# Causal masking of the diagonal score strips in the row-maximum pass moved from TensorE to a fused add-and-max on VectorE

A Trainium2 kernel in raw Bass, reviewed for correctness before it was run.

## The reference

~~~python
import numpy as np
import jax
import jax.numpy as jnp
def _softmax(x, axis=-1):
    return jax.nn.softmax(x, axis=axis)
def _gelu(x):
    return jax.nn.gelu(x, approximate=True)
def _silu(x):
    return jax.nn.silu(x)
def _sigmoid(x):
    return jax.nn.sigmoid(x)
def _layernorm(x, axis=-1, eps=1e-05):
    m = jnp.mean(x, axis=axis, keepdims=True)
    v = jnp.var(x, axis=axis, keepdims=True)
    return (x - m) / jnp.sqrt(v + eps)
def _scatter_add(tgt, idx, src, axis=0):
    return tgt.at[idx].add(src)
def _segment_sum(src, seg, n):
    return jax.ops.segment_sum(src, seg, n)
kernel_name = 'mk_prb_d1_jaxref_r8_7c9216'
def setup_inputs(seed: int=0):
    np.random.seed(seed)
    _w = jnp.asarray
    def _L0_attn_setup():
        import jax, jax.numpy as jnp
        import numpy as np
        B, S, E, H = (2, 256, 256, 16)
        D = E // H
        ROPE_BASE = 10000.0
        def rotate_half(x):
            x1 = x[..., ::2]
            x2 = x[..., 1::2]
            return jnp.stack((-x2, x1), axis=-1).reshape(x.shape[:-1] + (x.shape[-1],))
        def rope_cos_sin(seq_len, head_dim, start_pos=0):
            inv_freq = 1.0 / ROPE_BASE ** (jnp.arange(0, head_dim, 2, dtype=jnp.float32) / head_dim)
            positions = jnp.arange(start_pos, start_pos + seq_len, dtype=jnp.float32)
            freqs = jnp.outer(positions, inv_freq)
            emb = jnp.concatenate([freqs, freqs], axis=-1)
            return (emb[None, None].astype(jnp.float32), emb)
        key = jax.random.key(seed)
        k1, k2, k3 = jax.random.split(key, 3)
        x = jax.random.normal(k1, (B, S, E), dtype=jnp.float32)
        Wqkv = jax.random.normal(k2, (3 * E, E), dtype=jnp.float32) * E ** (-0.5)
        Wout = jax.random.normal(k3, (E, E), dtype=jnp.float32) * E ** (-0.5)
        return {'x': x, 'Wqkv': Wqkv, 'Wout': Wout}
    _L0_attn_in = _L0_attn_setup()
    def _L0_ffn_setup():
        import jax, jax.numpy as jnp
        import numpy as np
        B, S, DIM = (4, 64, 256)
        E, INTER = (32, 128)
        G, TOPK_G, TOPK = (8, 4, 6)
        ROUTE_SCALE = 2.5
        SHARED_INTER = 2 * INTER
        def _gate(xf, gate_w):
            scores = jax.nn.sigmoid(xf @ gate_w.T)
            gs = scores.reshape(-1, G, E // G)
            group_scores = gs.max(axis=-1)
            _, gidx = jax.lax.top_k(group_scores, TOPK_G)
            gmask = jnp.any(jnp.arange(G)[None, None, :] == gidx[:, :, None], axis=1)
            masked = jnp.where(gmask[:, :, None], gs, -jnp.inf).reshape(-1, E)
            _, idx = jax.lax.top_k(masked, TOPK)
            w = jnp.take_along_axis(scores, idx, axis=1)
            w = w / jnp.sum(w, axis=-1, keepdims=True) * ROUTE_SCALE
            return (w, idx)
        key = jax.random.key(seed)
        ks = jax.random.split(key, 8)
        sd = 0.02
        return {'x': jax.random.normal(ks[0], (B, S, DIM), jnp.float32), 'gate_w': jax.random.normal(ks[1], (E, DIM), jnp.float32) * sd, 'w11': jax.random.normal(ks[2], (E, INTER, DIM), jnp.float32) * sd, 'w33': jax.random.normal(ks[3], (E, INTER, DIM), jnp.float32) * sd, 'w22': jax.random.normal(ks[4], (E, DIM, INTER), jnp.float32) * sd, 'sw1': jax.random.normal(ks[5], (SHARED_INTER, DIM), jnp.float32) * sd, 'sw2': jax.random.normal(ks[6], (DIM, SHARED_INTER), jnp.float32) * sd, 'sw3': jax.random.normal(ks[7], (SHARED_INTER, DIM), jnp.float32) * sd}
    _L0_ffn_in = _L0_ffn_setup()
    _d = {'L0_attn_x': _L0_attn_in['x'], 'L0_attn_Wqkv': _L0_attn_in['Wqkv'], 'L0_attn_Wout': _L0_attn_in['Wout'], 'L0_ffn_gate_w': _L0_ffn_in['gate_w'], 'L0_ffn_w11': _L0_ffn_in['w11'], 'L0_ffn_w33': _L0_ffn_in['w33'], 'L0_ffn_w22': _L0_ffn_in['w22'], 'L0_ffn_sw1': _L0_ffn_in['sw1'], 'L0_ffn_sw2': _L0_ffn_in['sw2'], 'L0_ffn_sw3': _L0_ffn_in['sw3']}
    _x0 = _d['L0_attn_x']
    _d['L0_attn_x'] = jax.random.normal(jax.random.fold_in(jax.random.key(seed), 1), (1, 2048, 256), dtype=_x0.dtype)
    del _x0
    return _d
def reference(L0_attn_x, L0_attn_Wqkv, L0_attn_Wout, L0_ffn_gate_w, L0_ffn_w11, L0_ffn_w33, L0_ffn_w22, L0_ffn_sw1, L0_ffn_sw2, L0_ffn_sw3):
    def _L0_attn_ref(x, Wqkv, Wout):
        import jax, jax.numpy as jnp
        import numpy as np
        B, S, E, H = (2, 256, 256, 16)
        D = E // H
        ROPE_BASE = 10000.0
        def rotate_half(x):
            x1 = x[..., ::2]
            x2 = x[..., 1::2]
            return jnp.stack((-x2, x1), axis=-1).reshape(x.shape[:-1] + (x.shape[-1],))
        def rope_cos_sin(seq_len, head_dim, start_pos=0):
            inv_freq = 1.0 / ROPE_BASE ** (jnp.arange(0, head_dim, 2, dtype=jnp.float32) / head_dim)
            positions = jnp.arange(start_pos, start_pos + seq_len, dtype=jnp.float32)
            freqs = jnp.outer(positions, inv_freq)
            emb = jnp.concatenate([freqs, freqs], axis=-1)
            return (emb[None, None].astype(jnp.float32), emb)
        batch, seq_len, emb = x.shape
        scale = D ** (-0.5)
        qkv = x @ Wqkv.T
        qkv = qkv.reshape(batch, seq_len, 3, H, D)
        qkv = jnp.transpose(qkv, (2, 0, 3, 1, 4))
        q, k, v = (qkv[0], qkv[1], qkv[2])
        inv_freq = 1.0 / ROPE_BASE ** (jnp.arange(0, D, 2, dtype=jnp.float32) / D)
        positions = jnp.arange(seq_len, dtype=jnp.float32)
        freqs = jnp.outer(positions, inv_freq)
        emb_ang = jnp.concatenate([freqs, freqs], axis=-1)
        cos = jnp.cos(emb_ang)[None, None]
        sin = jnp.sin(emb_ang)[None, None]
        q = q * cos + rotate_half(q) * sin
        k = k * cos + rotate_half(k) * sin
        scores = jnp.einsum('bhqd,bhkd->bhqk', q, k) * scale
        causal = jnp.arange(seq_len)[None, :] > jnp.arange(seq_len)[:, None]
        scores = jnp.where(causal[None, None], -jnp.inf, scores)
        attn = jax.nn.softmax(scores, axis=-1)
        out = jnp.einsum('bhqk,bhkd->bhqd', attn, v)
        out = jnp.transpose(out, (0, 2, 1, 3)).reshape(batch, seq_len, emb)
        return out @ Wout.T
    def _L0_ffn_ref(x, gate_w, w11, w33, w22, sw1, sw2, sw3):
        import jax, jax.numpy as jnp
        import numpy as np
        B, S, DIM = (4, 64, 256)
        E, INTER = (32, 128)
        G, TOPK_G, TOPK = (8, 4, 6)
        ROUTE_SCALE = 2.5
        SHARED_INTER = 2 * INTER
        def _gate(xf, gate_w):
            scores = jax.nn.sigmoid(xf @ gate_w.T)
            gs = scores.reshape(-1, G, E // G)
            group_scores = gs.max(axis=-1)
            _, gidx = jax.lax.top_k(group_scores, TOPK_G)
            gmask = jnp.any(jnp.arange(G)[None, None, :] == gidx[:, :, None], axis=1)
            masked = jnp.where(gmask[:, :, None], gs, -jnp.inf).reshape(-1, E)
            _, idx = jax.lax.top_k(masked, TOPK)
            w = jnp.take_along_axis(scores, idx, axis=1)
            w = w / jnp.sum(w, axis=-1, keepdims=True) * ROUTE_SCALE
            return (w, idx)
        xf = x.reshape(-1, DIM)
        T = xf.shape[0]
        w, idx = _gate(xf, gate_w)
        c = jnp.zeros((T, E), xf.dtype).at[jnp.arange(T)[:, None], idx].add(w)
        g = jnp.einsum('td,eid->tei', xf, w11)
        u = jnp.einsum('td,eid->tei', xf, w33)
        act = jax.nn.silu(g) * u
        y = jnp.einsum('tei,te,edi->td', act, c, w22)
        shared = jax.nn.silu(xf @ sw1.T) * (xf @ sw3.T) @ sw2.T
        return (y + shared).reshape(x.shape)
    x = L0_attn_x
    xn = _layernorm(x, axis=-1)
    x = x + _L0_attn_ref(xn, L0_attn_Wqkv, L0_attn_Wout) + _L0_ffn_ref(xn, L0_ffn_gate_w, L0_ffn_w11, L0_ffn_w33, L0_ffn_w22, L0_ffn_sw1, L0_ffn_sw2, L0_ffn_sw3)
    return x
_drawn_inputs = setup_inputs
def setup_inputs(seed=0):
    import zlib
    import numpy as np
    out = dict(_drawn_inputs(seed))
    spreads = {}
    factors = {'L0_ffn_gate_w': 5.798,
     'L0_ffn_w11': 5.267,
     'L0_ffn_w33': 5.205,
     'L0_ffn_w22': 5.219,
     'L0_ffn_sw1': 3.82,
     'L0_ffn_sw2': 3.806,
     'L0_ffn_sw3': 3.792}
    for name, (base, spread) in spreads.items():
        noise = np.random.default_rng([zlib.crc32(name.encode()), seed]).standard_normal(out[name].shape)
        drawn = base * np.exp(spread * noise) if base else spread * noise
        out[name] = jnp.asarray(drawn.astype(out[name].dtype))
    for name, factor in factors.items():
        out[name] = (out[name] * factor).astype(out[name].dtype)
    return out
~~~

## The kernel before

This version passed the check below.

Parts that the change does not touch are left out, as marked.

~~~python
from contextlib import ExitStack
import numpy as np
import concourse.bass as bass
from concourse import mybir
ALU = mybir.AluOpType
ACT = mybir.ActivationFunctionType
AX = mybir.AxisListType
F32 = mybir.dt.float32
BF16 = mybir.dt.bfloat16
I32 = mybir.dt.int32
U32 = mybir.dt.uint32
F16 = mybir.dt.float16
P = 128
T = 2048
NT = T // P
D = 256
DC = D // P
H = 16
DH = D // H
HG = 4
NG = H // HG
GW = HG * DH
E = 32
INTER = 128
G = 8
EG = E // G
TOPK_G = 4
TOPK = 6
ROUTE_SCALE = 2.5
EPS = 1e-5
SLOT_TILES = T * TOPK // P + E
SLOTS = SLOT_TILES * P
ATTN_SCALE = DH ** -0.5
TERMS = 6
KQ = TERMS * DH
KM = KQ + 3
CH = 512
NCH = T // CH
TPC = CH // P
QT4 = NT // 4
NB = 4
FT = 4
XR = 8
HOT = 4
XW = D + E
AHEAD = 4
TOKENS_FROM, TOKENS_TO = 8, 50
EXPERTS_AT = (1, NCH - 1)
PROJECT_FROM = 146
VW = 32
MASKED = -1e30
SATURATED = 16.6355
GONE = -1e30
SENTINEL = 1e38
PICKED = 2e38
C_QK, C_V, C_G, C_U, C_L = 0, 2 * D, 3 * D, 4 * D, 5 * D
C_END = C_L + E
EARLY, LATE = slice(0, QT4), slice(QT4, NT)
SPLIT = 3
SLOT_TERM = ((0, 0, 1, 1, 0, 2), (0, 1, 0, 1, 2, 0))
COLS = 2 * D // P
STORES = 2 * TERMS * 2
ROUTE_PIECES, SLOT_PIECES = 13, 14
# ... lines 64 to 78 left out
def whole_order():
# ... lines 80 to 104 left out
    at = 0
    def some(everything=False):
        nonlocal at
        at += 1
# ... lines 109 to 173 left out
def layer(nc, x, wqkvT, sw1T, sw3T, gateT, sw2T, woutT, wexp, cos, sin, out):
    xn_dram = nc.dram_tensor("normed_rows", [T, XW], F32, kind="Internal").ap()
    term_rows = nc.dram_tensor("term_rows", [2, H, TERMS, DH, T], BF16, kind="Internal").ap()
    yg_dram = nc.dram_tensor("expert_rows", [SLOTS, D], F32, kind="Internal").ap()
    opening, early, late = whole_order()
    order = opening + early + late
    A_AT, D_AT = places(order, for_scalar), places(order, for_vector)
    A_BANK = banks_in_turn(order)
    PV_AT = places(order, lambda step: step[0] == "pv")
    OE_AT = places(order, lambda step: step[0] == "oe")
    MC_AT = places(order, lambda step: step[0] == "mc")
    with ExitStack() as ctx:
        def sb(name, shape, dt=F32):
            return ctx.enter_context(nc.sbuf_tensor(name, shape, dt))
        def sem(name):
            return ctx.enter_context(nc.semaphore(name))
        d_ring = [ctx.enter_context(nc.psum_tensor(f"vector_banks{i}", [P, 2, 512], F32)) for i in range(2)]
        bank = [d_ring[0][:, 0, :], d_ring[0][:, 1, :], d_ring[1][:, 0, :], d_ring[1][:, 1, :]]
        bank += [ctx.enter_context(nc.psum_tensor(f"bank{i}", [P, 512], F32)) for i in range(4, 8)]
# ... lines 193 to 211 left out
        QW = HG * T // 2
        EARLY_WORDS = 15360
# ... lines 214 to 229 left out
        ident = sb("ident", [P, P])
        identb = sb("identb", [P, P], BF16)
        wcat = before_probs([P, DC, C_END])
        wout = sb("wout", [P, DC, D])
# ... lines 234 to 271 left out
        triu = sb("triu", [P, P], BF16)
        onesb = sb("onesb", [P, P], BF16)
        ones_e = routing([P, E])
        cnt = routing([P, E], I32)
        pad = routing([P, E])
        ends = sb("ends", [P, E])
        tile_at = sb("tile_at", [P, 1])
        tile_i = sb("tile_i", [P, 1], I32)
        owner = sb("owner", [P, 1])
        owner_cmp = routing([P, E])
        owner_row = sb("owner_row", [1, P], I32)
        ends_row = sb("ends_row", [1, E], I32)
        slot = sb("slot", [P, NT, 8])
        slot_i = sb("slot_i", [P, NT, TOPK], U32)
        tok_i = sb("tok_i", [P, SLOT_TILES], U32)
        slot_w = sb("slot_w", [P, SLOT_TILES])
        tok_sum = sb("tok_sum", [P, SLOT_TILES])
        QK = turned[:, :].bitcast(BF16)
        def q_turned(rows, j, q0, w):
            return QK[rows, j * T + q0:j * T + q0 + w]
        def k_turned(par, rows, j, k0, w):
            at = (1 + par) * HG * T + j * T + k0
            return QK[rows, at:at + w]
        def term_bank(t, kind):
            at = 7 if kind else {NT - 2: 5, NT - 1: 4}.get(t, 0)
            return bank[at][:, 0:SPLIT * P].bitcast(BF16).rearrange("p (n a w) -> p n a w", a=2, w=P)
        V4 = sb("V4", [P, NT, HG, VW])
        more_probs = first_words[:, 0:2 * 2 * CH]
        PT = [half[:, i * 2 * CH:(i + 1) * 2 * CH].rearrange("p (h q) -> p h q", q=CH)
              for half, i in ((probs, 0), (probs, 1), (probs, 2), (probs, 3), (more_probs, 0), (more_probs, 1))]
        mask_q = sb("mask_q", [P, P], BF16)
        mask_k = sb("mask_k", [P, P], BF16)
        mpart = sb("mpart", [P, TPC, HG, NCH])
        mneg = sb("mneg", [P, TPC * HG])
        mrem = sb("mrem", [P, TPC * HG])
        mcat = sb("mcat", [P, TPC * HG, 3], BF16)
        oT = sb("oT", [P, CH])
        rden = sb("rden", [P, TPC, HG])
        wt = xn_all[:, 0:NB * 3, :].rearrange("p (b a) d -> p b (a d)", b=NB)
        wt_flat = xn_all[:, 0:NB * 3, :].rearrange("p a d -> p (a d)")
        xg = ffn([P, XR, XW])
        otT = [ffn([P, DC, P]) for b in range(2)]
        xgT = [ffn_probs([P, DC, P]) for b in range(2)]
        eth = [ffn_probs([P, INTER]) for b in range(2)]
        em = [ffn_probs([P, INTER]) for b in range(2)]
        eh = [ffn_probs([P, INTER]) for b in range(2)]
        ehT = [ffn_probs([P, P]) for b in range(2)]
        ysb = [ffn_probs([P, FT, D]) for b in range(2)]
        names = """x_in w_in tables_in w2_in xn_stored ident_made counts_made
            var_ready root_ready scales_ready xn_ready qk_ready xT_psum xT_ready proj_done rope_done proj_read act_ready hm_ready hT_psum hT_ready
            shared_done shared_added terms_made terms_turned terms_read terms_stored ones_made ones_in
            sig_exp pick_ready counted counts_read ranked ranks_read owner_ready owner_psum owner_row_ready plan_ready slots_ready
            routed weights_stored hot_made tok_ready slot_w_made
            vector_bank_full vector_bank_read scalar_bank_full scalar_bank_read
            v4_ready mcat_ready pv_done o_read
            exp_x_psum exp_x_ready gu_done gate_ready exp_h_ready exp_hT_psum exp_hT_ready y_done y_read weights_in written""".split()
        s = {n: sem(n) for n in names}
        rows_in = [sem(f"rows_in{b}") for b in range(XR)]
        q_in = [sem(f"q_in{c}") for c in range(NCH)]
        k_in = [[sem(f"k_in{b}_{c}") for c in range(NCH)] for b in range(2)]
        y_stored = [sem(f"y_stored{b}") for b in range(2)]
# ... lines 333 to 335 left out
        def _(sp):
# ... lines 337 to 349 left out
            sp.wait_ge(s["ident_made"], 1)
            sp.dma_start(QK[KQ:KM, HG * T:2 * HG * T].rearrange("p (a n) -> p a n", n=P),
                         onesb[0:KM - KQ, :].unsqueeze(1).to_broadcast([KM - KQ, HG * T // P, P])).then_inc(s["ones_made"], 16)
            def load_terms(kind, g, c):
                at, arrived = (0, q_in[c]) if kind == 0 else ((1 + parity(g)) * HG * T, k_in[parity(g)][c])
                sp.dma_start(QK[0:KQ, at:at + HG * T].rearrange("p (h q) -> p h q", q=T)[:, :, c * CH:(c + 1) * CH],
                             term_rows[kind, g * HG:(g + 1) * HG, :, :, c * CH:(c + 1) * CH].rearrange("h s d t -> (s d) h t")
                             ).then_inc(arrived, 16)
            def store_weights(quarter):
# ... lines 359 to 361 left out
            def used(g, c):
                sp.wait_ge(s["scalar_bank_full"], A_AT["st", g, c, TPC * (c + 1) - 1, HG - 1] + 1)
            for quarter in range(4):
                sp.wait_ge(s["xn_ready"], QT4 * (quarter + 1))
# ... lines 366 to 370 left out
                for kind in range(2):
                    for place, n in enumerate(SLOT_TERM[kind]):
                        for half in range(2):
                            sp.dma_start(term_rows[kind, half * H // 2:(half + 1) * H // 2, place, :, quarter * CH:(quarter + 1) * CH],
                                         staged[quarter % 2][:, n, 2 * kind + half, :]).then_inc(s["terms_stored"], 16)
                sp.wait_ge(s["terms_stored"], 16 * STORES * (quarter + 1))
                for kind in range(2):
                    load_terms(kind, 0, quarter)
            def load(e, b, first=False):
                if not first:
                    end = sp.value_load(ends_row[0:1, bass.ds(e - NB, 1)], min_val=1, max_val=SLOT_TILES + 1)
# ... lines 382 to 390 left out
            sp.wait_ge(s["ones_made"], 16)
            sp.dma_start(QK[KQ:KM, 2 * HG * T:3 * HG * T], QK[KQ:KM, HG * T:2 * HG * T]).then_inc(s["ones_in"], 16)
            store_weights(3)
            sp.wait_ge(s["plan_ready"], 1)
            sp.wait_ge(s["xn_stored"], 16 * 4)
            for b in range(NB):
                load(b, b, True)
            for c in range(NCH):
                used(0, c)
# ... lines 400 to 414 left out
                load_terms(0, 3, c)
            for t in range(NT):
                sp.wait_ge(s["vector_bank_read"], D_AT["oM", t] + 1)
                sp.dma_start(out[t * P:(t + 1) * P, :], res[:, t, :]).then_inc(s["written"], 16)
            sp.wait_ge(s["written"], 16 * NT)
        @block.gpsimd
        def _(gp):
            gp.memset(V4[:, :, :, :], 0.0)
            gp.memset(ident[:, :], 0.0)
            gp.memset(identb[:, :], 0.0)
            gp.memset(mask_q[:, :], 0.0)
            gp.memset(mask_k[:, :], 0.0)
            gp.memset(triu[:, :], 1.0)
            gp.memset(onesb[:, :], 1.0)
            gp.memset(ones_e[:, :], 1.0)
            gp.memset(gx[:, :, G:], SENTINEL)
            gp.memset(ex[:, :, E:], SENTINEL)
            gp.iota(tile_i[:, :], [[0, 1]], base=0, channel_multiplier=P)
            gp.iota(row_i[:, :], [[1, P]], base=0, channel_multiplier=0)
            gp.iota(token_i[:, :], [[P, NT]], base=0, channel_multiplier=1)
            gp.drain()
            gp.tensor_copy(count_from_0[:, :], row_i[:, :])
            gp.tensor_copy(token[:, :], token_i[:, :])
            gp.drain()
            gp.tensor_scalar(count_from_1[:, :], count_from_0[:, :], 1.0, None, ALU.add)
            gp.drain()
            gp.memset(V4[:, :, :, DH:DH + 1], 1.0)
            for m in (ident, identb):
                gp.affine_select(out=m[:, :], in_=m[:, :], compare_op=ALU.not_equal, fill=1.0, base=0,
                                 pattern=[[-1, P]], channel_multiplier=1)
            gp.affine_select(out=mask_q[:, :], in_=mask_q[:, :], compare_op=ALU.is_ge, fill=MASKED, base=0,
                             pattern=[[-1, P]], channel_multiplier=1)
            gp.affine_select(out=mask_k[:, :], in_=mask_k[:, :], compare_op=ALU.is_ge, fill=MASKED, base=0,
                             pattern=[[1, P]], channel_multiplier=-1)
            gp.affine_select(out=triu[:, :], in_=triu[:, :], compare_op=ALU.is_gt, fill=0.0, base=0,
                             pattern=[[1, P]], channel_multiplier=-1)
            gp.tensor_copy(tile_at[:, :], tile_i[:, :]).then_inc(s["ident_made"], 1)
            def split_terms(t, b):
                gp.wait_ge(s["qk_ready"], t + 1)
                if t >= 2:
                    gp.wait_ge(s["terms_turned"], 2 * (t - 1))
                gp.tensor_copy(split[b][:, 0, :], qk[b][:, :])
                gp.drain()
                gp.tensor_tensor(left[:, :], qk[b][:, :], split[b][:, 0, :], ALU.subtract)
                gp.drain()
                gp.tensor_copy(split[b][:, 1, :], left[:, :])
                gp.drain()
                gp.tensor_tensor(split[b][:, 2, :], left[:, :], split[b][:, 1, :], ALU.subtract).then_inc(s["terms_made"], 1)
                gp.drain()
            def gated_up(t, b):
                gp.wait_ge(s["hm_ready"], t + 1)
                if t >= 2:
                    gp.wait_ge(s["hT_psum"], t - 1)
                gp.tensor_tensor(hb[b][:, :], hm[b][:, :], u1[b][:, :], ALU.mult).then_inc(s["act_ready"], 1)
                gp.drain()
            for t in range(NT - 1):
                split_terms(t, t % 2)
                gated_up(t, t % 2)
            gated_up(NT - 1, (NT - 1) % 2)
            split_terms(NT - 1, (NT - 1) % 2)
            gp.wait_ge(s["slots_ready"], 1)
# ... lines 476 to 504 left out
            def combine(tiles):
                for j in range(TOPK):
                    for t in tiles:
                        if t >= AHEAD or j:
                            gp.wait_ge(combined[t % AHEAD], 16 * (TOPK * (t // AHEAD) + j))
                        gp.indirect_dma_start(res[:, t, :], None, yg_dram,
                                              bass.IndirectOffsetOnAxis(ap=slot_i[:, t, j:j + 1], axis=0),
                                              compute_op=ALU.add).then_inc(combined[t % AHEAD], 16)
            for tiles in range(0, NT, AHEAD):
                combine(range(tiles, tiles + AHEAD))
        @block.scalar
        def _(act):
            A = nc.scalar.activation
            def copy(dst, src):
                return A(dst, src, ACT.Copy)
            def norm(t):
                A(xn_all[:, t, :], res[:, t, :], ACT.Identity, bias=shift[:, t:t + 1], scale=rstd[:, t:t + 1]
                  ).then_inc(s["xn_ready"], 1)
            def row_turned(t, b, early=False):
                act.wait_ge(s["xT_psum"], t + 1)
                if not early:
                    act.wait_ge(s["proj_done"], t - 1)
                copy(xT[b][:, :, :], bank[0][:, 0:D].rearrange("p (c n) -> p c n", n=P)).then_inc(s["xT_ready"], 1)
            def proj_read(t, b, early=False):
                act.wait_ge(s["proj_done"], t + 1)
                if not early:
# ... lines 531 to 535 left out
                copy(logit[:, bass.ds(t, 1), :].rearrange("p a n -> p (a n)"), bank[5][:, D:D + E]).then_inc(s["proj_read"], 1)
            def hidden_turned(t, b, early=False):
                act.wait_ge(s["hT_psum"], t + 1)
                if not early:
                    act.wait_ge(s["shared_done"], t - 1)
                copy(hT[b][:, :, :], bank[7][:, 0:D].rearrange("p (c n) -> p c n", n=P)).then_inc(s["hT_ready"], 1)
            def terms_turned(t, kind):
                act.wait_ge(s["terms_turned"], 2 * t + (1 if kind else 2))
                if t >= 2 * QT4:
                    act.wait_ge(s["terms_stored"], 16 * STORES * (t // QT4 - 1))
# ... lines 546 to 641 left out
        def _(dve):
            V = nc.vector
            def rope(t, b):
# ... lines 645 to 657 left out
                dve.drain()
                V.tensor_tensor(qk[b][:, :], rope_c[:, :], rope_s[:, :], ALU.add).then_inc(s["qk_ready"], 1)
            def shared_act(t, b, early):
                dve.wait_ge(s["proj_read"], t + 1)
                if not early:
                    dve.wait_ge(s["act_ready"], t - 1)
                V.scalar_tensor_tensor(out=hm[b][:, :], in0=th[b][:, :], scalar=1.0, in1=g1[b][:, :],
                                       op0=ALU.add, op1=ALU.mult).then_inc(s["hm_ready"], 1)
                dve.drain()
            def shared_add(t):
                dve.wait_ge(s["shared_done"], t + 1)
                row = res[:, bass.ds(t, 1), :].rearrange("p a n -> p (a n)")
                V.tensor_tensor(row, row, bank[6][:, 0:D], ALU.add).then_inc(s["shared_added"], 1)
            def statistics(tiles, part):
                dve.wait_ge(s["x_in"], 16 * part)
# ... lines 673 to 677 left out
                dve.drain()
                V.tensor_scalar(var[:, tiles], mv[:, tiles, 1], EPS, None, ALU.add).then_inc(s["var_ready"], 1)
                dve.wait_ge(s["root_ready"], part)
                V.reciprocal(rstd[:, tiles], root[:, tiles])
# ... lines 682 to 759 left out
            def find_slots():
                dve.wait_ge(s["counted"], 1)
                V.tensor_scalar(cnt[:, :], gu_bank[:, 0:E], float(P - 1), None, ALU.add).then_inc(s["counts_read"], 1)
                dve.drain()
                yield
                V.tensor_scalar(cnt[:, :], cnt[:, :], P.bit_length() - 1, None, ALU.arith_shift_right)
                dve.drain()
                yield
                V.tensor_scalar(pad[:, :], cnt[:, :], 1.0, float(P), ALU.max, ALU.mult)
                dve.drain()
                yield
                V.tensor_tensor_scan(ends[:, :], ones_e[:, :], pad[:, :], 0.0, ALU.mult, ALU.add)
                dve.drain()
                yield
# ... lines 774 to 776 left out
                yield
                V.tensor_reduce(owner[:, :], owner_cmp[:, :], AX.X, ALU.add)
                dve.wait_ge(s["ranked"], 1)
                V.scalar_tensor_tensor(out=key[:, :, :], in0=gu_bank[:, :].rearrange("p (t e) -> p t e", e=E), scalar=1.0,
                                       in1=pad[:, :].unsqueeze(1).to_broadcast([P, NT, E]),
                                       op0=ALU.add, op1=ALU.add).then_inc(s["ranks_read"], 1)
                dve.drain()
                yield
# ... lines 785 to 788 left out
                for t in range(NT // 2):
                    V.max(out=slot[:, t, :], in_=key[:, t, :])
                yield
                for t in range(NT // 2, NT):
                    V.max(out=slot[:, t, :], in_=key[:, t, :])
                dve.drain()
                yield
                V.tensor_scalar(slot_i[:, :, :], slot[:, :, 0:TOPK], 1.0, None, ALU.subtract)
                dve.drain()
                yield
                V.tensor_scalar(hi_i[:, :, :], slot_i[:, :, :], P.bit_length() - 1, None, ALU.arith_shift_right)
                dve.drain()
                yield
                V.tensor_scalar(hi[:, :, :], hi_i[:, :, :], 1.0, None, ALU.mult)
                dve.drain()
                yield
                V.scalar_tensor_tensor(out=lo1[:, :, :], in0=hi[:, :, :], scalar=-float(P), in1=slot[:, :, 0:TOPK],
                                       op0=ALU.mult, op1=ALU.add).then_inc(s["slots_ready"], 1)
                yield
                dve.wait_ge(s["owner_psum"], 1)
                V.tensor_copy(owner_row[0:1, :], gu_bank[0:1, 256:256 + P]).then_inc(s["owner_row_ready"], 1)
                dve.drain()
                V.tensor_scalar(ends_row[0:1, :], ends[0:1, :], 1.0 / P, 1.0, ALU.mult, ALU.add).then_inc(s["plan_ready"], 1)
            slot_steps = find_slots()
            def attend(steps):
                for step in steps:
                    n = D_AT.get(step)
                    ring = d_ring[n % 2] if n is not None else None
                    if step[0] == "mx":
                        _, g, c, t, j, p = step
                        w = CH if p < c else (t % TPC + 1) * P
                        dve.wait_ge(s["vector_bank_full"], n + 1)
                        V.tensor_reduce(mpart[:, t % TPC, 2 * j:2 * j + 2, p], ring[:, :, 0:w], AX.X,
                                        ALU.max).then_inc(s["vector_bank_read"], 1)
                    elif step[0] == "route":
                        next(routing_steps, None)
                    elif step[0] == "slots":
                        next(slot_steps, None)
                    elif step[0] == "mc":
                        c = step[2]
                        dve.drain()
                        V.tensor_reduce(mneg[:, :].rearrange("p (t h) -> p t h", h=HG), mpart[:, :, :, 0:c + 1], AX.X, ALU.max)
                        dve.drain()
                        V.tensor_scalar(mcat[:, :, 0], mneg[:, :], -1.0, None, ALU.mult)
                        dve.drain()
                        V.scalar_tensor_tensor(out=mrem[:, :], in0=mneg[:, :], scalar=-1.0, in1=mcat[:, :, 0],
                                               op0=ALU.mult, op1=ALU.subtract)
                        dve.drain()
                        V.tensor_copy(mcat[:, :, 1], mrem[:, :])
                        dve.drain()
                        V.tensor_tensor(mcat[:, :, 2], mrem[:, :], mcat[:, :, 1], ALU.subtract).then_inc(s["mcat_ready"], 1)
                    elif step[0] == "mt":
                        _, g, c = step
                        dve.wait_ge(s["vector_bank_full"], n + 1)
                        V.tensor_copy(QK[KQ:KM, 0:HG * T].rearrange("p (h q) -> p h q", q=T)[:, :, c * CH:(c + 1) * CH],
                                      ring[KQ:KM, :, :].rearrange("p a b -> p (a b)").bitcast(BF16).rearrange("p (h q) -> p h q", q=CH)
                                      ).then_inc(s["vector_bank_read"], 1)
                    elif step[0] == "oT":
                        t = step[1]
                        dve.wait_ge(s["vector_bank_full"], n + 1)
                        V.tensor_copy(otT[t % 2][:, :, :], ring[:, 0, 0:D].rearrange("p (c n) -> p c n", n=P)
                                      ).then_inc(s["vector_bank_read"], 1)
                    elif step[0] == "oM":
                        t = step[1]
                        dve.wait_ge(s["vector_bank_full"], n + 1)
                        dve.wait_ge(combined[t % TPC], 16 * TOPK * (t // TPC + 1))
                        V.tensor_tensor(res[:, t, :], res[:, t, :], ring[:, 0, 0:D], ALU.add).then_inc(s["vector_bank_read"], 1)
                    elif step[0] == "ot":
                        _, g, c = step
                        dve.wait_ge(s["vector_bank_full"], n + 1)
                        o4 = ring[:, 0, :].rearrange("p (t h v) -> p t h v", t=TPC, h=HG)
                        V.reciprocal(rden[:, :, :], o4[:, :, :, DH])
                        dve.drain()
                        V.tensor_tensor(o_all[:, TPC * c:TPC * (c + 1), g * GW:(g + 1) * GW].rearrange("p t (h d) -> p t h d", d=DH),
                                        o4[:, :, :, 0:DH], rden[:, :, :].unsqueeze(3).to_broadcast([P, TPC, HG, DH]),
                                        ALU.mult).then_inc(s["vector_bank_read"], 1)
                    elif step[0] == "tok":
                        u = step[1]
                        dve.wait_ge(s["vector_bank_full"], n + 1)
                        dve.drain()
                        if u == 0:
                            V.tensor_copy(tok_sum[:, :], ring[:, 0, 0:SLOT_TILES]).then_inc(s["vector_bank_read"], 1)
                        else:
                            V.tensor_tensor(tok_sum[:, :], tok_sum[:, :], ring[:, 0, 0:SLOT_TILES], ALU.add).then_inc(s["vector_bank_read"], 1)
                        if u == NT // 2 - 1:
                            dve.drain()
# ... lines 875 to 884 left out
            def gated(n):
# ... lines 886 to 888 left out
                V.scalar_tensor_tensor(out=em[n % 2][:, :], in0=eth[n % 2][:, :], scalar=1.0, in1=bank[2 + n % 2][:, 0:INTER],
                                       op0=ALU.add, op1=ALU.mult)
                dve.wait_ge(s["slot_w_made"], n + 1)
                dve.drain()
# ... lines 893 to 902 left out
        def _(pe):
            mm = nc.tensor.matmul
            def turn(dst, src, eye):
                return nc.tensor.transpose(dst, src, eye)
            def turn_row(t, first=False):
                pe.wait_ge(s["xn_ready"], t + 1)
                if not first:
# ... lines 910 to 912 left out
                last.then_inc(s["xT_psum"], 1)
            def proj(t, b, first=False, early=False):
                pe.wait_ge(s["xT_ready"], t + 1)
                if not early:
# ... lines 917 to 925 left out
                last.then_inc(s["proj_done"], 1)
            def turn_hidden(t, b, first=False):
                pe.wait_ge(s["act_ready"], t + 1)
                if not first:
# ... lines 930 to 932 left out
                last.then_inc(s["hT_psum"], 1)
            def shared_down(t, b, first=False):
                pe.wait_ge(s["hT_ready"], t + 1)
                if not first:
                    pe.wait_ge(s["shared_added"], t)
                for c in range(DC):
                    last = mm(bank[6][:, 0:D], hT[b][:, c, :], sw2[:, c, :], start=c == 0, stop=c == DC - 1)
                last.then_inc(s["shared_done"], 1)
            def turn_terms(t, kind):
# ... lines 942 to 948 left out
                for n in range(SPLIT):
                    for a in range(2):
                        last = turn(term_bank(t, kind)[:, n, a, :], split[t % 2][:, n, (2 * kind + a) * P:(2 * kind + a + 1) * P],
                                    identb[:, :])
                last.then_inc(s["terms_turned"], 1)
            pe.wait_ge(s["ident_made"], 1)
            turn_row(0, True)
            pe.wait_ge(s["w_in"], 16 * 4)
            for t in range(NT):
# ... lines 958 to 973 left out
            expert_of = {}
            def weights(k):
                if k not in expert_of:
                    expert_of[k] = pe.value_load(owner_row[0:1, k:k + 1])
                return expert_of[k]
            def attend(steps):
                for step in steps:
                    n = D_AT.get(step)
                    if n is not None:
                        ring, full = d_ring[n % 2], s["vector_bank_full"]
                        if n >= 2:
                            pe.wait_ge(s["vector_bank_read"], n - 1)
                    n = A_AT.get(step)
                    if n is not None:
                        ring, full = bank[A_BANK[step][0]], s["scalar_bank_full"]
                        if A_BANK[step][1] is not None:
                            pe.wait_ge(s["scalar_bank_read"], A_BANK[step][1] + 1)
                        elif A_BANK[step][0] == 7:
                            pe.wait_ge(s["owner_row_ready"], 1)
                        else:
                            pe.wait_ge(s["terms_read"], 2 * NT)
                    if step[0] == "mx":
                        _, g, c, t, j, p = step
                        w = CH if p < c else (t % TPC + 1) * P
                        if step == strips(g, c)[0]:
                            pe.wait_ge(q_in[c], 16 * (g + 1))
                            pe.wait_ge(k_in[parity(g)][c], 16 * (g // 2 + 1))
                        par = parity(g)
                        for h in range(2):
                            last = mm(ring[:, h, 0:w], q_turned(slice(0, KQ), 2 * j + h, t * P, P),
                                      k_turned(par, slice(0, KQ), 2 * j + h, p * CH, w), start=True, stop=p < c)
                            if p == c:
                                last = mm(ring[:, h, w - P:w], identb[:, :], mask_q[:, :], start=False, stop=True)
                        last.then_inc(full, 1)
                    elif step[0] == "mt":
                        _, g, c = step
                        pe.wait_ge(s["mcat_ready"], MC_AT["mc", g, c] + 1)
                        for j in range(HG):
                            for t in range(TPC):
                                k = j % 2 * TPC + t
                                last = turn(ring[KQ:KM, j // 2, :].bitcast(BF16)[:, k * P:(k + 1) * P],
                                            mcat[:, t * HG + j, :], identb[:, :])
                        last.then_inc(full, 1)
                    elif step[0] == "st":
                        _, g, c, kb, h = step
                        off = max(0, kb - TPC * c) * P
                        if kb == 0 and h == 0:
                            pe.wait_ge(s["vector_bank_read"], D_AT["mt", g, c] + 1)
                            if c == 0 and g == 0:
                                pe.wait_ge(s["ones_made"], 16)
                            if c == 0 and g == 1:
                                pe.wait_ge(s["ones_in"], 16)
                        diag = kb >= TPC * c
                        last = mm(ring[:, 0:CH - off], k_turned(parity(g), slice(0, KM), h, kb * P, P),
                                  q_turned(slice(0, KM), h, c * CH + off, CH - off), start=True, stop=not diag)
                        if diag:
                            last = mm(ring[:, 0:P], identb[:, :], mask_k[:, :], start=False, stop=True)
                        last.then_inc(full, 1)
                    elif step[0] == "pv":
                        _, g, c, kb = step
                        off = max(0, kb - TPC * c) * P
                        v = PV_AT[step]
                        if kb == 0 and c == 0:
# ... lines 1037 to 1042 left out
                        for h in range(HG):
                            last = mm(pv_bank[VW * h:VW * (h + 1), off:CH], V4[:, kb, h, :],
                                      PT[(2 * v + h // 2) % 6][:, h % 2, 0:CH - off],
                                      start=kb == 0, stop=kb == TPC * (c + 1) - 1, skip_group_check=True)
                        last.then_inc(s["pv_done"], 1)
                    elif step[0] == "ot":
                        _, g, c = step
                        pe.wait_ge(s["o_read"], OE_AT["oe", g, c] + 1)
                        for t in range(TPC):
                            last = turn(ring[:, 0, t * P:(t + 1) * P], oT[:, t * P:(t + 1) * P], ident[:, :])
                        last.then_inc(full, 1)
                    elif step[0] == "oT":
                        t = step[1]
                        pe.wait_ge(s["vector_bank_read"], D_AT["ot", NG - 1, t // TPC] + 1)
                        for c in range(DC):
                            last = turn(ring[:, 0, c * P:(c + 1) * P], o_all[:, t, c * P:(c + 1) * P], ident[:, :])
                        last.then_inc(full, 1)
                    elif step[0] == "oM":
                        t = step[1]
                        pe.wait_ge(s["vector_bank_read"], D_AT["oT", t] + 1)
                        for c in range(DC):
                            last = mm(ring[:, 0, 0:D], otT[t % 2][:, c, :], wout[:, c, :], start=c == 0, stop=c == DC - 1)
                        last.then_inc(full, 1)
                    elif step[0] == "tok":
                        u = step[1]
                        for t in (2 * u, 2 * u + 1):
                            pe.wait_ge(s["hot_made"], t + 1)
                            for j in range(TOPK):
                                last = mm(ring[:, 0, 0:SLOT_TILES], lo_hot[t % HOT][:, j, :], hi_hot[t % HOT][:, j, :],
                                          start=t == 2 * u and j == 0, stop=t == 2 * u + 1 and j == TOPK - 1)
                        last.then_inc(full, 1)
                    elif step[0] == "counts":
                        pe.wait_ge(s["pick_ready"], 4)
                        pe.wait_ge(s["terms_read"], 2 * NT)
                        for t in range(NT):
                            last = mm(gu_bank[:, 0:E], onesb[:, :], pickb[:, t, :], start=t == 0, stop=t == NT - 1)
                        last.then_inc(s["counted"], 1)
                    elif step[0] == "ranks":
# ... lines 1081 to 1087 left out
                    elif step[0] == "owner":
                        pe.wait_ge(s["ranks_read"], 1)
                        pe.wait_ge(s["owner_ready"], 1)
                        mm(gu_bank[0:1, 256:256 + P], owner[:, 0:1], ident[:, :], start=True, stop=True).then_inc(s["owner_psum"], 1)
            pe.wait_ge(s["rope_done"], NT)
            pe.wait_ge(s["proj_read"], NT)
# ... lines 1094 to 1099 left out
            attend(early)
            pe.wait_ge(s["vector_bank_read"], 1 + max(D_AT[step] for step in early if step in D_AT))
            pe.wait_ge(s["scalar_bank_read"], 1 + max(A_AT[step] for step in early if step in A_AT))
            pe.wait_ge(s["o_read"], 1 + max(OE_AT[step] for step in early if step in OE_AT))
            pe.wait_ge(s["tok_ready"], 1)
            pe.wait_ge(s["plan_ready"], 1)
# ... lines 1106 to 1122 left out
            def down(n):
# ... lines 1124 to 1127 left out
                mm(bank[6 + n % 2][:, 0:D], ehT[n % 2][:, :], wt_flat[:, bass.ds(at + 2 * D, D)],
                   start=True, stop=True).then_inc(s["y_done"], 1)
            pe.sem_inc(s["y_done"], 1)
            for n in range(SLOT_TILES + 3):
# ... lines 1132 to 1149 left out
def kernel(L0_attn_x, L0_attn_Wqkv, L0_attn_Wout, L0_ffn_gate_w, L0_ffn_w11, L0_ffn_w33, L0_ffn_w22,
# ... lines 1151 to 1171 left out
    args = [nc.dram_tensor(n, a.shape, mybir.dt.from_np(a.dtype), kind="ExternalInput").ap() for n, a in arrays.items()]
    out = nc.dram_tensor("out", [T, D], F32, kind="ExternalOutput").ap()
# ... lines 1174 to 1177 left out
~~~

## The change

The row-maximum pass computes score strips on TensorE and reduces them on VectorE. Diagonal strips used to get their causal mask from a second matmul, `identb` times `mask_q`, accumulated into the bank. This version drops that matmul. It widens `mask_q` to a full strip with the triangle in its last 128 columns, and lets `tensor_tensor_reduce` add the mask and take the maximum in one VectorE instruction per head. The elementwise result goes to a throwaway tile, `masked`, and only the maximum lands in `mpart`.

~~~diff
--- before.py
+++ after.py
@@ -298,9 +298,10 @@
         V4 = sb("V4", [P, NT, HG, VW])
         more_probs = first_words[:, 0:2 * 2 * CH]
         PT = [half[:, i * 2 * CH:(i + 1) * 2 * CH].rearrange("p (h q) -> p h q", q=CH)
               for half, i in ((probs, 0), (probs, 1), (probs, 2), (probs, 3), (more_probs, 0), (more_probs, 1))]
-        mask_q = sb("mask_q", [P, P], BF16)
+        mask_q = sb("mask_q", [P, CH], BF16)
+        masked = sb("masked", [P, CH], BF16)
         mask_k = sb("mask_k", [P, P], BF16)
         mpart = sb("mpart", [P, TPC, HG, NCH])
         mneg = sb("mneg", [P, TPC * HG])
         mrem = sb("mrem", [P, TPC * HG])
@@ -441,9 +442,9 @@
             gp.memset(V4[:, :, :, DH:DH + 1], 1.0)
             for m in (ident, identb):
                 gp.affine_select(out=m[:, :], in_=m[:, :], compare_op=ALU.not_equal, fill=1.0, base=0,
                                  pattern=[[-1, P]], channel_multiplier=1)
-            gp.affine_select(out=mask_q[:, :], in_=mask_q[:, :], compare_op=ALU.is_ge, fill=MASKED, base=0,
+            gp.affine_select(out=mask_q[:, CH - P:], in_=mask_q[:, CH - P:], compare_op=ALU.is_ge, fill=MASKED, base=0,
                              pattern=[[-1, P]], channel_multiplier=1)
             gp.affine_select(out=mask_k[:, :], in_=mask_k[:, :], compare_op=ALU.is_ge, fill=MASKED, base=0,
                              pattern=[[1, P]], channel_multiplier=-1)
             gp.affine_select(out=triu[:, :], in_=triu[:, :], compare_op=ALU.is_gt, fill=0.0, base=0,
@@ -817,10 +818,15 @@
                     if step[0] == "mx":
                         _, g, c, t, j, p = step
                         w = CH if p < c else (t % TPC + 1) * P
                         dve.wait_ge(s["vector_bank_full"], n + 1)
-                        V.tensor_reduce(mpart[:, t % TPC, 2 * j:2 * j + 2, p], ring[:, :, 0:w], AX.X,
-                                        ALU.max).then_inc(s["vector_bank_read"], 1)
+                        if p < c:
+                            last = V.tensor_reduce(mpart[:, t % TPC, 2 * j:2 * j + 2, p], ring[:, :, 0:w], AX.X, ALU.max)
+                        else:
+                            for h in range(2):
+                                last = V.tensor_tensor_reduce(masked[:, 0:w], ring[:, h, 0:w], mask_q[:, CH - w:CH], 1.0, GONE,
+                                                              ALU.add, ALU.max, mpart[:, t % TPC, 2 * j + h, p:p + 1])
+                        last.then_inc(s["vector_bank_read"], 1)
                     elif step[0] == "route":
                         next(routing_steps, None)
                     elif step[0] == "slots":
                         next(slot_steps, None)
@@ -1000,11 +1006,9 @@
                             pe.wait_ge(k_in[parity(g)][c], 16 * (g // 2 + 1))
                         par = parity(g)
                         for h in range(2):
                             last = mm(ring[:, h, 0:w], q_turned(slice(0, KQ), 2 * j + h, t * P, P),
-                                      k_turned(par, slice(0, KQ), 2 * j + h, p * CH, w), start=True, stop=p < c)
-                            if p == c:
-                                last = mm(ring[:, h, w - P:w], identb[:, :], mask_q[:, :], start=False, stop=True)
+                                      k_turned(par, slice(0, KQ), 2 * j + h, p * CH, w), start=True, stop=True)
                         last.then_inc(full, 1)
                     elif step[0] == "mt":
                         _, g, c = step
                         pe.wait_ge(s["mcat_ready"], MC_AT["mc", g, c] + 1)
~~~

## The check

The check is the build for the chip, then a run in the instruction-level simulator with its race detector on. The run must end, and the outputs must be finite and agree with the reference within bounds. The ways it can end:

A. it passes
B. a data race: two accesses to the same memory (SBUF, PSUM or DRAM) that nothing orders, a PSUM bank conflict among them
C. a semaphore race: a wait that different increments can meet, or an increment or clear that is not ordered with a wait and can change what the wait sees
D. deadlock or hang: instructions wait on each other for ever, whether the build finds the cycle, the simulator stops, or the run times out
E. NaN or inf turns up in an output or on the way
F. wrong values: finite, but they differ from the reference by more than the check allows
G. a read of memory that was never written or still holds another tile's data, or an access out of bounds
H. the build refuses the kernel: no space, an operand or instruction that the hardware rules do not allow, or a check of the builder such as low-precision accumulation
I. the chip stops the program with an error

## The review, before the run

**Same-engine hazards on `masked` (least trusted).** Every diagonal step issues two `tensor_tensor_reduce` instructions that both write `masked[:, 0:w]`, with no drain between them. Step n+1 can follow step n with no semaphore path between them. TensorE waits only for `vector_bank_read >= n - 1`, which orders steps two apart. This is write after write on one in-order queue, and nothing ever reads `masked`. The documented VectorE hazard is a read after write, where the reader sees stale data. TensorE did the same on PSUM in the old code, where the mask matmul followed the score matmul. A detector that calls any undrained overlap on one engine a race would object. The visible VectorE code has no undrained precedent, so this stays open.

**`mpart`.** Head h writes `mpart[:, t % TPC, 2 * j + h, p:p + 1]`. These are the same two words that the old reduce wrote as `2*j:2*j+2`. The reader in "mc" starts with `dve.drain()`, so the read after write is covered. Only `0:c + 1` is read, and p never exceeds c.

**PSUM ring.** TensorE now issues one matmul per head with `start=True, stop=True`, each into its own bank of `[P, 2, 512]`. No accumulation group is left open. VectorE waits for `vector_bank_full >= n + 1` before either read. The increment rides on the second reduce only, so the first reduce's read of bank 0 relies on in-order completion. The GpSimd setup makes the same assumption: several `affine_select`s precede the single `ident_made` increment without a drain.

**Semaphore counts.** `last.then_inc(s["vector_bank_read"], 1)` runs once per "mx" step on both branches, as before. `full` is still incremented once per step. No wait value needs to move.

**`mask_q` producer and consumer.** GpSimd zeroes all 512 columns with `memset(mask_q[:, :], 0.0)`, drains, and then fills the triangle in `CH - P:`. VectorE is the new reader, and its "mx" branch does not wait on `ident_made` itself. TensorE does, with `pe.wait_ge(s["ident_made"], 1)`, before anything that leads to `vector_bank_full`. VectorE waits on that, so the order is transitive.

**Indices.** For w = 128, 256, 384 and 512, `mask_q[:, CH - w:CH]` has w columns. It gives w-128 zeros followed by the triangle, which lines up with the diagonal block at `w-P:w` of the strip. The predicate p - x >= 0 keeps keys up to the query, as the old tile did.

**Operands.** One tensor input is in PSUM and the other in SBUF, and both start at partition 0. Mixed fp32 and bf16 inputs already appear in `V.tensor_tensor(mcat[:, :, 2], mrem, mcat[:, :, 1], ...)`. `accum_out` is `[P, 1]` fp32. The call is positional: scale 1.0, initial value `GONE`, ops add then max. A different parameter order, or a builder rule against the bf16 output, would make the build refuse it. Maximum is not a summing reduction, and the accumulator itself is fp32.

**Numerics.** A score plus -1e30 is finite, and the starting value -1e30 never wins, because each row has its own diagonal key. Even if the maximum passed through bf16, it would only shift the softmax slightly. The "st" matmul subtracts the same value from every key of a row, and the ones column of `V4` normalises with it. The "st" pass still applies `mask_k`.

**Space.** `mask_q` grows by 768 bytes per partition and `masked` adds 1024, so 1792 bytes in all. The kernel overlays many buffers, so SBUF is clearly well used. The left-out allocations prevent an exact total. This is a real but modest risk.

**Other uses.** The diff touches every visible use of `mask_q` except the `memset`. `masked` is write-only, so there is no uninitialised read.

Chances: A 60, B 20, C 1, D 1, E 1, F 3, G 1, H 12, I 1.

Forecast: A.

## The result

The version failed with a data race.

~~~text
RaceCondition: Single-core race (core 0)
WRITE(masked) without proper synchronization with prior op WRITE(masked) which is DVE instruction #223, but this WRITE is only synchronized with DVE instructions through #220.
Prior Instruction I-7814 : DVE TENSOR_TENSOR_REDUCE_ADD_MAX wait:S[vector_bank_full]>=1 out=[dt.bfloat16@masked_set:[[512, 128], [1, 128]], dt.float32@mpart_set:[[64, 128], [1, 1]]] in=[dt.float32@vector_banks0_set:[[1024, 128], [1, 128]], dt.bfloat16@mask_q_set+384:[[512, 128], [1, 128]], -1000000000000000000000000000000, 1] isa_opcode=174 verify=True op_name=TENSOR_TENSOR_REDUCE_ADD_MAX rd1_en=True subdim=0 shape=CustomDveShape.TTSS imm2=0.0 row=1 perf_max=0 stateful=False 
Current Instruction I-7815 : DVE TENSOR_TENSOR_REDUCE_ADD_MAX out=[dt.bfloat16@masked_set:[[512, 128], [1, 128]], dt.float32@mpart_set+4:[[64, 128], [1, 1]]] in=[dt.float32@vector_banks0_set+512:[[1024, 128], [1, 128]], dt.bfloat16@mask_q_set+384:[[512, 128], [1, 128]], -1000000000000000000000000000000, 1] isa_opcode=174 verify=True op_name=TENSOR_TENSOR_REDUCE_ADD_MAX rd1_en=True subdim=0 shape=CustomDveShape.TTSS imm2=0.0 row=1 perf_max=0 stateful=False 
~~~

## The repair

A later version passed the same check. Against the failing version:

~~~diff
--- before.py
+++ after.py
@@ -294,19 +294,18 @@
             return QK[rows, at:at + w]
         def term_bank(t, kind):
             at = 7 if kind else {NT - 2: 5, NT - 1: 4}.get(t, 0)
             return bank[at][:, 0:SPLIT * P].bitcast(BF16).rearrange("p (n a w) -> p n a w", a=2, w=P)
         V4 = sb("V4", [P, NT, HG, VW])
         more_probs = first_words[:, 0:2 * 2 * CH]
         PT = [half[:, i * 2 * CH:(i + 1) * 2 * CH].rearrange("p (h q) -> p h q", q=CH)
               for half, i in ((probs, 0), (probs, 1), (probs, 2), (probs, 3), (more_probs, 0), (more_probs, 1))]
         mask_q = sb("mask_q", [P, CH], BF16)
-        masked = sb("masked", [P, CH], BF16)
         mask_k = sb("mask_k", [P, P], BF16)
         mpart = sb("mpart", [P, TPC, HG, NCH])
         mneg = sb("mneg", [P, TPC * HG])
         mrem = sb("mrem", [P, TPC * HG])
         mcat = sb("mcat", [P, TPC * HG, 3], BF16)
         oT = sb("oT", [P, CH])
         rden = sb("rden", [P, TPC, HG])
         wt = xn_all[:, 0:NB * 3, :].rearrange("p (b a) d -> p b (a d)", b=NB)
         wt_flat = xn_all[:, 0:NB * 3, :].rearrange("p a d -> p (a d)")
@@ -817,19 +816,19 @@
                     ring = d_ring[n % 2] if n is not None else None
                     if step[0] == "mx":
                         _, g, c, t, j, p = step
                         w = CH if p < c else (t % TPC + 1) * P
                         dve.wait_ge(s["vector_bank_full"], n + 1)
                         if p < c:
                             last = V.tensor_reduce(mpart[:, t % TPC, 2 * j:2 * j + 2, p], ring[:, :, 0:w], AX.X, ALU.max)
                         else:
                             for h in range(2):
-                                last = V.tensor_tensor_reduce(masked[:, 0:w], ring[:, h, 0:w], mask_q[:, CH - w:CH], 1.0, GONE,
+                                last = V.tensor_tensor_reduce(ring[:, h, 0:w], ring[:, h, 0:w], mask_q[:, CH - w:CH], 1.0, GONE,
                                                               ALU.add, ALU.max, mpart[:, t % TPC, 2 * j + h, p:p + 1])
                         last.then_inc(s["vector_bank_read"], 1)
                     elif step[0] == "route":
                         next(routing_steps, None)
                     elif step[0] == "slots":
                         next(slot_steps, None)
                     elif step[0] == "mc":
                         c = step[2]
                         dve.drain()
~~~

## Which parts matter

Each of these was run through the same check:

- only the part of the repair at lines 826 to 826 (from `last = V.tensor_tensor_reduce(masked[:, 0:w], ring[:, h, 0:w], mask_q[`) of the failing version: passed the check

## Why

**The fault.** On a diagonal strip, the VectorE branch of "mx" runs

`for h in range(2): last = V.tensor_tensor_reduce(masked[:, 0:w], ring[:, h, 0:w], ...)`

Both heads read different PSUM banks and write different words of `mpart`. Both send their elementwise result to the same `masked[:, 0:w]`. No drain, wait or semaphore stands between them. Only the second instruction carries `then_inc`, and nothing waits on that increment before the two writes meet.

**How the message comes about.** The operands identify the trip.
- The prior instruction waits for `vector_bank_full>=1`. The code waits for `n + 1`, so n = 0, the first step that uses the vector ring.
- Its mask operand starts at element 384 with 128 columns. `CH - w` = 512 - 128, so w = 128 and `t % TPC` = 0.
- The two `mpart` outputs are at offsets 0 and +4. The innermost size is NCH = 4, so these are heads 0 and 1 with j = 0 and p = 0. A diagonal strip has p == c, so c = 0.
- The two inputs start at 0 and +512 of `vector_banks0`, which are `ring[:, 0]` and `ring[:, 1]`.

I-7814 is therefore head 0 of that step and I-7815 is head 1. Head 0 writes 128 columns of `masked`, and head 1 writes the same 128. The printed line for I-7815 shows no wait. The detector counts it as ordered only after VectorE instructions through #220, while the earlier write is #223. It does not take queue order as ordering of the two writes, so it reports write after write on the first diagonal step.

**A second overlap of the same kind.** Consecutive diagonal steps also share `masked`. For ring step n, TensorE waits only for `vector_bank_read` >= n - 1, so step n does not wait for step n - 1. Every strip of chunk 0 is diagonal, because p cannot be below 0. The run stopped at the first pair and never tested this one.

**The repair.** The destination becomes `ring[:, h, 0:w]`, the instruction's own PSUM input.
- Within a step the two heads now write different banks, so they share no bytes.
- Neighbouring steps use different rings, through `d_ring[n % 2]`.
- Steps n and n + 2 share a ring, but TensorE refills it only after the `vector_bank_read` wait, and VectorE then waits for `vector_bank_full`.
- The masked scores left in the bank are not needed: the version before the change, which passed, also left masked scores there, and each score matmul into it has `start=True`.
- The output is now fp32, which suits a VectorE write to PSUM.

This removes the unordered overlap on `masked`; it does not merely hide it from the checker. The changed call alone passed the check. Deleting the `masked` allocation has nothing to do with the cure and only frees 1024 bytes per partition.

A single `dve.drain()` between the heads, or one scratch tile per head, should separate the reported pair (not run). Neither would by itself order neighbouring diagonal steps.

**Not settled.** The printout does not say which event gave the ordering through #220, nor whether a drain at each step would have satisfied the detector.

## On a chip

Probably only the checker objects: `masked` is written and never read in the code shown, so whichever write lands last cannot change a result, and the two maxima go to different words of `mpart`. The Trainium skill's page "VectorE: DVE Perf Modes" reports stale data for a read after write with no semaphore between, a case that does not arise on `masked`; nothing shown tested this code on a chip.

## The review in hindsight

The review named the cause exactly, the two undrained writes to `masked`, and called it the least trusted place. It then forecast A and gave B 20.

The step that went wrong was to rest the forecast on "This is write after write on one in-order queue, and nothing ever reads `masked`." The sentence is true, but it argues about values and about how the engine behaves. The check asks whether something orders two overlapping accesses, whether or not the bytes are ever read. The review said that the point stays open, yet the forecast counted on the detector crediting queue order.

The precedent offered was "TensorE did the same on PSUM". That concerns two matmuls of one accumulation group on another engine and says nothing of VectorE.

The code offered nearer evidence:
- In the GpSimd setup, `gp.memset(V4[:, :, :, :], 0.0)` and the later `gp.memset(V4[:, :, :, DH:DH + 1], 1.0)` are a plain write after write on one engine, with `gp.drain()` between them, though those drains also serve other instructions.
- The visible VectorE instructions that run back to back without a drain, such as the `V.max` loop into `slot[:, t, :]`, write disjoint places.

The review itself noted that "The visible VectorE code has no undrained precedent". That should have moved the forecast towards B. Its semaphore counts, mask layout and numerics agree with the repaired version, which keeps them and passed.

## What to carry to other kernels

When an instruction gains a throwaway output, treat that output as a real buffer: list every instruction that writes it and name what orders each pair, on one engine too. This race detector reported two back-to-back VectorE writes to a tile that nothing reads. For a discarded result, look for a place where the existing handshake already gives exclusive use, as the repair does by writing back into the PSUM strip that the instruction reads, and check that place's own write rules, such as 4-byte elements in PSUM. Check neighbouring loop trips as well as neighbouring instructions within one trip.
